# A change to a kernel

A Trainium2 kernel in raw Bass. Each change is traced through the code before it is run; then its result is given, and at the end why.

## The inputs

From the reference program:

~~~python
kernel_name = 'mk_dlrm_tower_d1_rec_r8_6bf48a'
~~~

The reference program's inputs, by name, type and shape:

~~~text
dense_ctx: float32 [512, 16]
ids: int32 [512, 39]
tbl_0: float32 [12500, 16]
tbl_1: float32 [1000, 16]
tbl_2: float32 [125000, 16]
tbl_3: float32 [1000, 16]
tbl_4: float32 [125000, 16]
tbl_5: float32 [12500, 16]
tbl_6: float32 [1000, 16]
tbl_7: float32 [125000, 16]
tbl_8: float32 [12500, 16]
tbl_9: float32 [1000, 16]
tbl_10: float32 [12500, 16]
tbl_11: float32 [125000, 16]
tbl_12: float32 [125000, 16]
tbl_13: float32 [125000, 16]
tbl_14: float32 [1250, 16]
tbl_15: float32 [1000, 16]
tbl_16: float32 [125000, 16]
tbl_17: float32 [1000, 16]
tbl_18: float32 [1250, 16]
tbl_19: float32 [12500, 16]
tbl_20: float32 [125000, 16]
tbl_21: float32 [12500, 16]
tbl_22: float32 [125000, 16]
tbl_23: float32 [125000, 16]
tbl_24: float32 [1000, 16]
tbl_25: float32 [1000, 16]
tbl_26: float32 [125000, 16]
tbl_27: float32 [1000, 16]
tbl_28: float32 [1250, 16]
tbl_29: float32 [125000, 16]
tbl_30: float32 [12500, 16]
tbl_31: float32 [125000, 16]
tbl_32: float32 [12500, 16]
tbl_33: float32 [12500, 16]
tbl_34: float32 [12500, 16]
tbl_35: float32 [125000, 16]
tbl_36: float32 [12500, 16]
tbl_37: float32 [12500, 16]
tbl_38: float32 [1000, 16]
W_top1: float32 [400, 512]
b_top1: float32 [512]
W_top2: float32 [512, 256]
b_top2: float32 [256]
W_top3: float32 [256, 1]
L0_rec_W0: float32 [128, 1521]
L0_rec_b0: float32 [128]
L0_rec_W1: float32 [128, 4992]
L0_rec_b1: float32 [128]
L0_rec_W2: float32 [128, 4992]
L0_rec_b2: float32 [128]
~~~

## The kernel

This version passes the check below. Lines that stand in the diff are not repeated here, as marked.

~~~python
import concourse.bass as bass
from concourse import mybir
from contextlib import ExitStack
FP32 = mybir.dt.float32
FP32R = mybir.dt.float32r
INT32 = mybir.dt.int32
ALU = mybir.AluOpType
ACT = mybir.ActivationFunctionType
AX = mybir.AxisListType
B, F, D, H, CTX = 512, 39, 16, 128, 16
TOP1, TOP2 = 512, 256
BLOCK_B, MACRO_B, TILE_B = 128, 32, 8
BLOCKS = B // BLOCK_B
MACROS = BLOCK_B // MACRO_B
TILES = MACRO_B // TILE_B
COLS = MACRO_B * D
SHIFTS = (F + 1) // 2
STACK = 3
ROWS = STACK * F
GROUPS = -(-SHIFTS // STACK)
SHIFT = [[k + GROUPS * i for i in range(STACK)] for k in range(GROUPS)]
GROUP_ROWS = [F * sum(s < SHIFTS for s in SHIFT[k]) for k in range(GROUPS)]
XX_ROWS = ROWS + GROUPS - 1
Z_RING = 3
QUADS = 10
# ... lines 26 to 34 stand in the diff
S_Z1 = 1
# ... lines 36 to 42 stand in the diff
C1 = TOP1 // 128
C2 = TOP2 // 128
W1_PARTS = 3
TILES_BLOCK = MACROS * TILES
CHAIN_TILE = 20
A_TILE = 5
SUM_TILE = 3
def need(engine, sem, value):
    if isinstance(value, int) and value <= 0:
        return
    engine.wait_ge(sem, value)
def build(nc, table, ids, base_d, eye_d, w0_d, w1_d, w2_d, b1_d, cols_d, wt1_d, wt2_d, ctx_d, out):
    with ExitStack() as ctx:
        def sb(name, shape, dt=FP32):
            return ctx.enter_context(nc.sbuf_tensor(name, shape, dt))
        def bank(name):
            return ctx.enter_context(nc.psum_tensor(name, [128, 512], FP32))
        def sem(name):
            return ctx.enter_context(nc.semaphore(name))
        row_of = sb("row_of", [ROWS, MACROS * BLOCKS * GATHERS], INT32)
        base = sb("base", [ROWS, MACROS * BLOCKS * GATHERS], INT32)
# ... lines 64 to 70 stand in the diff
        w2 = sb("w2", [H, F, H])
        g_all = sb("g_all", [H, GJ, BLOCK_B])
        w1_raw = g_all[:, 0:F, :].rearrange("k j h -> k (j h)")
        b1 = sb("b1", [128, H])
        cols = sb("cols", [128, C1 + 2 * C2 + 2])
        b2d = sb("b2d", [128, 1])
        wt1 = sb("wt1", [128, 3, TOP1])
        wt1c = sb("wt1c", [CTX, TOP1])
        wt2 = sb("wt2", [128, C1, TOP2])
        ctxt = sb("ctxt", [CTX, B])
        fac_a = sb("fac_a", [ROWS, 2, COLS])
# ... lines 82 to 87 stand in the diff
        x0t = sb("x0t", [128, 2, TILES, GJ])
        bd = sb("bd", [128, 2, TILES, TILE_B, GJ])
        start = sb("start", [128, 2, 3, H])
        prod = sb("prod", [128, 2, 4, 4 * H])
        parts = sb("parts", [128, 2, 8, H])
        chain = parts[:, :, 0:4, :]
        prod_sum = parts[:, :, 4:8, :].rearrange("p t a h -> p t (a h)")
        x2t = sb("x2t", [128, 2, H])
        z1 = sb("z1", [H, B])
        z2 = sb("z2", [H, BLOCK_B])
        z3 = sb("z3", [H, BLOCK_B])
        h1 = sb("h1", [128, C1, BLOCK_B])
        h2 = sb("h2", [128, C2, BLOCK_B])
        y = sb("y", [1, B])
        bt1 = [cols[:, c:c + 1] for c in range(C1)]
        bt2 = [cols[:, C1 + c:C1 + c + 1] for c in range(C2)]
        wt3 = [cols[:, C1 + C2 + c:C1 + C2 + c + 1] for c in range(C2)]
        b0 = cols[:, C1 + 2 * C2:C1 + 2 * C2 + 1]
        b2 = cols[:, C1 + 2 * C2 + 1:C1 + 2 * C2 + 2]
        p_u = [bank(f"p_u{i}") for i in range(RING)]
        p_x1 = bank("p_x1")
        p_g = bank("p_g")
        p_tower = bank("p_tower")
        idx_in = sem("idx_in")
        eye_in = sem("eye_in")
        w0_in = sem("w0_in")
        w1_in = [sem(f"w1_in{i}") for i in range(W1_PARTS)]
        w2_in = sem("w2_in")
        b1_in = sem("b1_in")
        cols_in = sem("cols_in")
# ... lines 118 to 123 stand in the diff
        w1l_made = sem("w1l_made")
        b2d_made = sem("b2d_made")
        x0_in = sem("x0_in")
        xx_in = sem("xx_in")
        xt_full = sem("xt_full")
        x0t_made = sem("x0t_made")
        a_in = [sem("a_in0"), sem("a_in1")]
        b_in = [sem(f"b_in{k}") for k in range(GROUPS)]
        z0_made = sem("z0_made")
        l0_added = sem("l0_added")
        x1f_made = sem("x1f_made")
        x1h_made = sem("x1h_made")
        x1l_made = sem("x1l_made")
        z1_made = sem("z1_made")
        bd_cleared = sem("bd_cleared")
        bd_in = [sem("bd_in0"), sem("bd_in1")]
        u_full = sem("u_full")
        a_scaled = sem("a_scaled")
        chained = sem("chained")
        summed = sem("summed")
        x2_made = sem("x2_made")
        g_full = sem("g_full")
        g_kept = sem("g_kept")
        z3_full = sem("z3_full")
        z3_made = sem("z3_made")
        h1_full = sem("h1_full")
        h1_made = sem("h1_made")
        h2_full = sem("h2_full")
        h2_made = sem("h2_made")
        y_full = sem("y_full")
        y_made = sem("y_made")
        stored = sem("stored")
        block = ctx.enter_context(nc.Block())
        def over_blocks(body):
            for n in range(BLOCKS):
# ... lines 159 to 185 stand in the diff
                                 ).then_inc(bd_in[par], 16)
            def body(n, has_prev, has_next):
                for m in range(MACROS):
                    M = n * MACROS + m
# ... lines 190 to 229 stand in the diff
                    p, m, t = tt % 2, tt // TILES, tt % TILES
                    pool.wait_ge(a_scaled, A_TILE * T + 3)
                    need(pool, x2_made, T - 1)
                    nc.gpsimd.tensor_tensor(out=prod_sum[:, p, :], in0=prod[:, p, 0, :], in1=prod[:, p, 1, :],
                                            op=ALU.add).then_inc(summed, 1)
                    for i in (2, 3):
                        pool.wait_ge(a_scaled, A_TILE * T + 2 + i)
# ... lines 237 to 259 stand in the diff
                nc.scalar.activation(x0t[:, par, :, 0:F],
# ... lines 261 to 273 stand in the diff
                act.wait_ge(g_full, T + 1)
                nc.scalar.activation(g_all[:, :, TILE_B * tt:TILE_B * (tt + 1)],
                                     p_g[:, 0:TILE_B * GJ].rearrange("h (b j) -> h j b", j=GJ),
                                     ACT.Copy).then_inc(g_kept, 1)
            def scale_quad(T, tt, q):
                p, par, t = tt % 2, (tt // TILES) % 2, tt % TILES
                act.wait_ge(u_full, QUADS * T + q + 1)
                if q == 0:
                    need(act, chained, CHAIN_TILE * (T - 2) + 4)
                    dst = start[:, p].rearrange("p a h -> p (a h)")
                else:
                    need(act, summed, SUM_TILE * (T - 2) + 3)
                    dst = prod[:, p, q // 2 - 1, :]
                u = p_u[(QUADS * tt + q) % RING]
                for i, j in enumerate(QUAD_J[q]):
                    last = nc.scalar.activation(dst[:, i * H:(i + 1) * H], u[:, i * H:(i + 1) * H], ACT.Copy,
                                                scale=x0t[:, par, t, j:j + 1])
                last.then_inc(a_scaled, 1)
            def tower_z(n):
                act.wait_ge(g_kept, TILES_BLOCK * (n + 1))
                nc.scalar.activation(z2[:], g_all[:, F, :], ACT.Copy).then_inc(z3_made, 1)
                act.wait_ge(z3_full, n + 1)
                nc.scalar.activation(z3[:], p_tower[:, 0:BLOCK_B], ACT.Identity, bias=b2d[:]).then_inc(z3_made, 1)
            def tower_h1(n, p_h1):
                act.wait_ge(h1_full, n + 1)
                for c in range(C1):
                    nc.scalar.activation(h1[:, c, :], p_h1[:, c * BLOCK_B:(c + 1) * BLOCK_B], ACT.Relu,
                                         bias=bt1[c]).then_inc(h1_made, 1)
            def tower_h2(n):
                act.wait_ge(h2_full, n + 1)
                for c in range(C2):
                    nc.scalar.activation(h2[:, c, :], p_tower[:, c * BLOCK_B:(c + 1) * BLOCK_B], ACT.Relu,
# ... lines 306 to 325 stand in the diff
                            if tt == 2:
                                need(act, z3_made, 2 * n)
                            keep_g(T - 2, (tt - 2) % TILES_BLOCK)
                        if has_prev and m == 0:
                            if s == S_Z3_OUT:
                                tower_z(n - 1)
                            if s == S_H1:
                                tower_h1(n - 1, p_tower)
                            if s == S_H2:
                                tower_h2(n - 1)
                            if s == S_Y:
# ... lines 337 to 355 stand in the diff
                keep_g(TILES_BLOCK * n + tt, tt)
            tower_z(n)
            tower_h1(n, p_u[0])
            tower_h2(n)
# ... lines 360 to 379 stand in the diff
            def chain_quad(T, tt, q):
                p, par, t = tt % 2, (tt // TILES) % 2, tt % TILES
                k = q // 2
                dve.wait_ge(u_full, QUADS * T + q + 1)
                if k == 0:
                    dve.wait_ge(a_scaled, A_TILE * T + 1)
                    need(dve, x2_made, T - 1)
                u = p_u[(QUADS * tt + q) % RING]
                for i, j in enumerate(QUAD_J[q]):
                    if k == 0:
                        add = b1[:] if i == 0 else start[:, p, i - 1, :]
                    else:
                        add = chain[:, p, i, :]
                        dve.wait_ge(chained, CHAIN_TILE * T + 4 * (k - 1) + i + 1)
                    nc.vector.scalar_tensor_tensor(
                        out=chain[:, p, i, :], in0=u[:, i * H:(i + 1) * H], scalar=x0t[:, par, t, j:j + 1],
                        in1=add, op0=ALU.mult, op1=ALU.add).then_inc(chained, 1)
            def fold_x2(T, p):
                dve.wait_ge(chained, CHAIN_TILE * (T + 1))
                dve.wait_ge(summed, SUM_TILE * (T + 1))
                need(dve, g_full, T - 1)
                nc.vector.tensor_reduce(out=x2t[:, p, :], in_=parts[:, p].rearrange("p a h -> p h a"),
                                        op=ALU.add, axis=AX.X).then_inc(x2_made, 1)
            def body(n, has_prev, has_next):
# ... lines 404 to 458 stand in the diff
                T0, q0 = divmod(QUADS * T + q - RING, QUADS)
                if T0 < 0:
                    return
                if q0 % 2 == 0:
                    pe.wait_ge(a_scaled, A_TILE * T0 + q0 // 2 + 1)
                else:
                    pe.wait_ge(chained, CHAIN_TILE * T0 + 4 * (q0 // 2 + 1))
            def quad(T, tt, q):
                par, t = (tt // TILES) % 2, tt % TILES
# ... lines 468 to 473 stand in the diff
                wl = w1l[:, js[0] * H:(js[-1] + 1) * H]
                nc.tensor.matmul(u, xh, wh, start=True, stop=False)
                nc.tensor.matmul(u, xh, wl, start=False, stop=False)
                nc.tensor.matmul(u, xl, wh, start=False, stop=True).then_inc(u_full, 1)
# ... lines 478 to 484 stand in the diff
            def tower_z3(n, j0, j1):
                if j0 == 0:
                    pe.wait_ge(g_kept, TILES_BLOCK * (n + 1))
                    pe.wait_ge(w2_in, 16)
                for j in range(j0, j1):
                    last = nc.tensor.matmul(p_tower[:, 0:BLOCK_B], w2[:, j, :], g_all[:, j, :],
                                            start=(j == 0), stop=(j == F - 1))
# ... lines 492 to 498 stand in the diff
                    nc.tensor.matmul(o, wt1[:, 0, h], z1[:, bass.ds(BLOCK_B * n, BLOCK_B)], start=(c == 0), stop=False)
                    nc.tensor.matmul(o, wt1c[:, h], ctxt[:, bass.ds(BLOCK_B * n, BLOCK_B)], start=False, stop=False)
            def tower_1_late(n, p_h1):
                pe.wait_ge(z3_made, 2 * (n + 1))
                for c in range(C1):
                    o, h = p_h1[:, c * BLOCK_B:(c + 1) * BLOCK_B], slice(c * 128, (c + 1) * 128)
                    nc.tensor.matmul(o, wt1[:, 1, h], z2[:], start=False, stop=False)
                    last = nc.tensor.matmul(o, wt1[:, 2, h], z3[:], start=False, stop=(c == C1 - 1))
                last.then_inc(h1_full, 1)
            def tower_2(n):
                for i in range(C1):
                    pe.wait_ge(h1_made, C1 * n + i + 1)
                    for c in range(C2):
                        last = nc.tensor.matmul(p_tower[:, c * BLOCK_B:(c + 1) * BLOCK_B], wt2[:, i, c * 128:(c + 1) * 128],
                                                h1[:, i, :], start=(i == 0 and c == 0),
                                                stop=(i == C1 - 1 and c == C2 - 1))
                last.then_inc(h2_full, 1)
            def tower_3(n):
                pe.wait_ge(h2_made, C2 * (n + 1))
                for i in range(C2):
# ... lines 519 to 538 stand in the diff
                            mm = (tt - 2) // TILES
                            layer2(T - 2, (tt - 2) % TILES_BLOCK, n * (MACROS // 2) + mm // 2, mm % 2)
                        if has_prev and m == 0:
                            if S_Z3 <= s < S_Z3_OUT:
                                tower_z3(n - 1, S_Z3_STEP * (s - S_Z3), min(F, S_Z3_STEP * (s - S_Z3 + 1)))
                            if s == S_H1:
                                pe.wait_ge(z3_made, 2 * n)
                                tower_1_early(n - 1, p_tower)
                                tower_1_late(n - 1, p_tower)
                            if s == S_H2:
                                pe.wait_ge(h1_made, C1 * n)
                                tower_2(n - 1)
# ... lines 551 to 562 stand in the diff
            pair = MACROS * BLOCKS // 2 - 1
            layer2(T - 1, TILES_BLOCK - 2, pair, 1)
            bank_free(T + 1, 0)
            tower_1_early(n, p_u[0])
            layer2(T, TILES_BLOCK - 1, pair, 1)
            tower_z3(n, 0, F)
            tower_1_late(n, p_u[0])
            tower_2(n)
            tower_3(n)
def kernel(**inputs):
    import numpy as np
    import concourse.bacc as bacc
    from concourse.bass_utils import run_bass_kernel_spmd
    x = {k: np.asarray(v) for k, v in inputs.items()}
    f32 = np.float32
    w0 = x["L0_rec_W0"].reshape(H, F, F)
    w0ab = np.zeros((STACK, F, 2, GROUPS, H), f32)
    for k in range(GROUPS):
        for i in range(STACK):
            a, b = (np.arange(F) - GROUPS * i) % F, (np.arange(F) + k) % F
            if SHIFT[k][i] < SHIFTS:
                w0ab[i, :, 0, k] = w0[:, a, b].T
            if 0 < SHIFT[k][i] < SHIFTS:
                w0ab[i, :, 1, k] = w0[:, b, a].T
    w0ab = w0ab.reshape(ROWS, 2 * GROUPS * H)
    w_j = {n: x[f"L0_rec_W{n}"].reshape(H, F, H).transpose(2, 1, 0).reshape(H, F * H) for n in (1, 2)}
    cols = np.concatenate([x["b_top1"].reshape(C1, 128).T, x["b_top2"].reshape(C2, 128).T,
                           x["W_top3"].reshape(C2, 128).T, x["L0_rec_b0"][:, None], x["L0_rec_b2"][:, None]], axis=1)
    sizes = [x[f"tbl_{f}"].shape[0] for f in range(F)]
    samples = np.pad(x["ids"].reshape(-1, MACRO_B, F), ((0, 0), (0, STACK * GATHERS - MACRO_B), (0, 0)))
    ids = samples.reshape(-1, STACK, GATHERS, F).transpose(1, 3, 0, 2).reshape(ROWS, -1)
    first_row = np.concatenate([[0], np.cumsum(sizes)[:-1]]).astype(np.int32)
    base = np.broadcast_to(np.tile(first_row, STACK)[:, None], ids.shape)
    arrays = {
        "table": np.concatenate([x[f"tbl_{f}"] for f in range(F)]),
        "ids": ids, "base": base,
        "eye": np.eye(2 * F, dtype=f32),
        "w0ab": w0ab, "w1": w_j[1], "w2": w_j[2],
        "b1": np.broadcast_to(x["L0_rec_b1"], (128, H)),
        "cols": cols, "wt1": x["W_top1"], "wt2": x["W_top2"], "ctx": x["dense_ctx"].T,
    }
    arrays = {k + "_in": np.ascontiguousarray(v) for k, v in arrays.items()}
    nc = bacc.Bacc("TRN2", target_bir_lowering=False, num_devices=1)
    def declare(name, a):
        return nc.dram_tensor(name, a.shape, mybir.dt.from_np(a.dtype), kind="ExternalInput").ap()
    args = [declare(name, a) for name, a in arrays.items()]
    out = nc.dram_tensor("out", (B, 1), FP32, kind="ExternalOutput").ap()
    build(nc, *args, out)
    result = run_bass_kernel_spmd(nc, [arrays], core_ids=[0])
    return result.results[0]["out"]
~~~

## The check

Each version is built for the chip and then run in the instruction-level simulator with its race detector on. The run must end, and the outputs must be finite and agree with the reference within bounds. A version can fail by a data race, a semaphore race, a deadlock, NaN or inf, wrong values, a read of memory that it has not written, or a refusal by the build. The simulator fills memory that was never written with NaN and refuses most reads of bytes that still belong to an earlier tile.

## Change 1, to the kernel above

~~~diff
--- before.py
+++ after.py
@@ -26,9 +26,19 @@
 GATHERS = -(-MACRO_B // STACK)
 GATHER_ROWS = [F * sum(c * GATHERS + g < MACRO_B for c in range(STACK)) for g in range(GATHERS)]
 STAGE_COLS = [D * min(GATHERS, MACRO_B - c * GATHERS) for c in range(STACK)]
-G_BATCH = [range(8, GATHERS), range(0, 3), range(3, 6), range(6, 8)]
-G_AHEAD = [2, 3, 3, 3]
 EMBS = 4
+FIRST_PARTS = [range(0, 3), range(3, 6), range(6, 8), range(8, GATHERS)]
+FIRST_G = [[(-((c - TILE_B * t) // STACK), -((c - TILE_B * (t + 1)) // STACK)) for c in range(STACK)]
+           for t in range(TILES)]
+FIRST_SAMPLES = [min(GATHERS, MACRO_B - c * GATHERS) for c in range(STACK)]
+REP_COLS = XX_ROWS
+F_X0, F_X0_OUT, F_PICK, F_PICK_OUT, F_XT_OUT, F_LAYER0, F_X1 = 0, 1, 3, 4, 5, 8, 9
+F_S_COLUMNS, F_S_XT = 31, 32
+F_S_PAIR = [30, 31, 32, 34, 35, 36, 37]
+F_S_ADD = [33, 34, 35, 36, 37, 38, 39]
+F_S_X1, F_S_Z1 = 39, 31
+GATHER_ORDER = [(M, g) for M in range(2, MACROS * BLOCKS) for g in range(GATHERS)]
+GATHER_QUOTA = [4] * 4 + [4, 4, 3, 3] + [3, 3, 3, 2] * (MACROS * BLOCKS - 2)
 S_COLUMNS = 2
 S_PAIR = [1 + 9 * k // 2 for k in range(GROUPS)]
 S_ADD = [s + 6 for s in S_PAIR]
@@ -36,7 +46,7 @@
 Q_X2 = 7
 Q_LAYER2 = 4
 S_Z3, S_Z3_STEP, S_Z3_OUT, S_H1, S_H2, S_Y = 15, 5, 23, 26, 31, 35
-QUAD_J = [list(range(36, 39))] + [list(range(4 * q, 4 * q + 4)) for q in range(9)]
+QUAD_J = [list(range(36, 39))] + [list(range(4 * q, 4 * q + 4)) for q in reversed(range(9))]
 SLOTS = TILES * QUADS
 RING = 5
 GJ = F + 1
@@ -64,7 +74,10 @@
         idx_all = sb("idx_all", [ROWS, MACROS * BLOCKS * GATHERS], INT32)
         emb = sb("emb", [ROWS, EMBS, GATHERS * D])
         xx = sb("xx", [XX_ROWS, 2, COLS])
-        eye = sb("eye", [2 * F, 2 * F])
+        eye = sb("eye", [ROWS, ROWS])
+        rep = sb("rep", [F, REP_COLS])
+        rep_a = sb("rep_a", [F, ROWS])
+        first_x0 = sb("first_x0", [F, COLS])
         w0 = sb("w0", [ROWS, GROUPS * H])
         w1h = sb("w1h", [H, F * H], FP32R)
         w1l = sb("w1l", [H, F * H], FP32R)
@@ -82,6 +95,7 @@
         fac_b = sb("fac_b", [ROWS, GROUPS, COLS])
         w0_parts = fac_b[:].rearrange("p k c -> p (k c)")[:, 0:2 * GROUPS * H].rearrange("p (a h) -> p a h", a=2)
         z0 = sb("z0", [ROWS, Z_RING, COLS])
+        first_z0 = z0[:].rearrange("p r c -> p (r c)")[:, 0:GROUPS * 128].rearrange("p (k c) -> p k c", c=128)
         x1f = sb("x1f", [H, COLS])
         x1h = sb("x1h", [H, 2, COLS], FP32R)
         x1l = sb("x1l", [H, 2, COLS], FP32R)
@@ -118,6 +132,23 @@
         tower_in = sem("tower_in")
         idx_made = sem("idx_made")
         gathered = [sem(f"gathered{i}") for i in range(EMBS)]
+        first_in = [sem(f"first_in{t}") for t in range(TILES)]
+        eye_cleared = sem("eye_cleared")
+        rep_in = sem("rep_in")
+        rep_a_made = sem("rep_a_made")
+        f_x0_full = sem("f_x0_full")
+        f_x0_made = sem("f_x0_made")
+        f_a_full = sem("f_a_full")
+        f_b_full = sem("f_b_full")
+        f_a_made = sem("f_a_made")
+        f_xt_full = sem("f_xt_full")
+        f_xt_made = sem("f_xt_made")
+        f_z_made = sem("f_z_made")
+        f_l0_full = sem("f_l0_full")
+        f_x1f_made = sem("f_x1f_made")
+        f_x1h_made = sem("f_x1h_made")
+        f_x1l_made = sem("f_x1l_made")
+        f_bd_in = sem("f_bd_in")
         ones_set = sem("ones_set")
         w0_summed = sem("w0_summed")
         w1h_made = sem("w1h_made")
@@ -159,27 +190,33 @@
                 body(n, n > 0, n < BLOCKS - 1)
         @block.sync
         def _(sp):
-            def spread(M, par, first=False):
+            def spread(M, par):
                 e = M % EMBS
-                sp.wait_ge(gathered[e], 16 * GATHERS * (M // EMBS + 1))
+                sp.wait_ge(gathered[e], 16 * GATHERS * (M // EMBS + (e > 0)))
                 at = 0
                 for c in range(STACK):
                     sp.dma_start(xx[0:F, par, at:at + STAGE_COLS[c]],
                                  emb[c * F:(c + 1) * F, e, 0:STAGE_COLS[c]]).then_inc(x0_in, 16)
                     at += STAGE_COLS[c]
-                sp.wait_ge(x0_in, 16 * STACK * (M + 1))
+                sp.wait_ge(x0_in, 16 * STACK * M)
                 for row in range(F, XX_ROWS, F):
                     rows = min(F, XX_ROWS - row)
                     sp.dma_start(xx[row:row + rows, par, :], xx[0:rows, par, :]).then_inc(xx_in, 16)
-                sp.wait_ge(xx_in, 16 * STACK * (M + 1))
+                sp.wait_ge(xx_in, 16 * STACK * M)
+                if M == 2:
+                    sp.wait_ge(f_z_made, 2 * TILES)
                 for i in range(STACK):
                     row = -GROUPS * i % F
                     sp.dma_start(fac_a[i * F:(i + 1) * F, par, :], xx[row:row + F, par, :]).then_inc(a_in[par], 16)
-                if first:
+                if M == 1:
                     sp.wait_ge(w0_summed, 1)
                 for k in range(GROUPS):
-                    need(sp, z0_made, GROUPS * (M - 1) + k + 1)
+                    need(sp, z0_made, GROUPS * (M - 2) + k + 1 if M > 1 else 0)
                     sp.dma_start(fac_b[0:GROUP_ROWS[k], k, :], xx[k:k + GROUP_ROWS[k], par, :]).then_inc(b_in[k], 16)
+            def place_first_bd(t, done):
+                for b in range(TILE_B):
+                    sp.dma_start(bd[b * D:(b + 1) * D, 0, t:t + 2, b, :], x0t[b * D:(b + 1) * D, 0, t:t + 2, :]
+                                 ).then_inc(done, 16)
             def place_bd(par):
                 for b in range(TILE_B):
                     sp.dma_start(bd[b * D:(b + 1) * D, par, :, b, :], x0t[b * D:(b + 1) * D, par, :, :]
@@ -190,40 +227,45 @@
                     if has_next or m < MACROS - 2:
                         spread(M + 2, m % 2)
                     elif m < MACROS - 1:
-                        sp.wait_ge(z0_made, GROUPS * (M + 2))
+                        sp.wait_ge(z0_made, GROUPS * (M + 1))
                     if has_next or m < MACROS - 1:
                         need(sp, g_full, TILES * M)
                         place_bd((m + 1) % 2)
             sp.dma_start(row_of[:], ids).then_inc(idx_in, 16)
             sp.dma_start(base[:], base_d).then_inc(idx_in, 16)
-            sp.dma_start(eye[:], eye_d).then_inc(eye_in, 16)
             sp.dma_start(fac_b[:].rearrange("p k c -> p (k c)")[:, 0:2 * GROUPS * H], w0_d).then_inc(w0_in, 16)
+            sp.dma_start(cols[:], cols_d).then_inc(cols_in, 16)
+            sp.dma_start(b1[:], b1_d).then_inc(b1_in, 16)
+            sp.wait_ge(first_in[0], 16 * len(FIRST_PARTS[0]))
             step = F * H // W1_PARTS
             for i in range(W1_PARTS):
-                sp.dma_start(w1_raw[:, i * step:(i + 1) * step], w1_d[:, i * step:(i + 1) * step]).then_inc(w1_in[i], 16)
-            sp.dma_start(cols[:], cols_d).then_inc(cols_in, 16)
-            sp.dma_start(b1[:], b1_d).then_inc(b1_in, 16)
-            spread(0, 0, first=True)
+                c = slice((W1_PARTS - 1 - i) * step, (W1_PARTS - i) * step)
+                sp.dma_start(w1_raw[:, c], w1_d[:, c]).then_inc(w1_in[i], 16)
+            sp.wait_ge(bd_cleared, 1)
+            sp.wait_ge(f_xt_made, 2)
+            place_first_bd(0, f_bd_in)
             spread(1, 1)
-            sp.wait_ge(x0t_made, 1)
-            sp.wait_ge(bd_cleared, 1)
-            place_bd(0)
+            sp.wait_ge(f_xt_made, TILES)
+            place_first_bd(2, bd_in[0])
             sp.dma_start(w2[:].rearrange("k j h -> k (j h)"), w2_d).then_inc(w2_in, 16)
             sp.dma_start(wt1[:], wt1_d[0:3 * 128, :].rearrange("(c p) n -> p c n", p=128)).then_inc(tower_in, 16)
             sp.dma_start(wt1c[:], wt1_d[3 * 128:3 * 128 + CTX, :]).then_inc(tower_in, 16)
             sp.dma_start(wt2[:], wt2_d.rearrange("(c p) n -> p c n", p=128)).then_inc(tower_in, 16)
-            sp.dma_start(ctxt[:], ctx_d).then_inc(tower_in, 16)
+            for c in range(STACK):
+                n, at = FIRST_SAMPLES[c], GATHERS * c
+                sp.dma_start(ctxt[:, c:MACRO_B:STACK], ctx_d[:, at:at + n], allow_slow_non_contiguous=True).then_inc(tower_in, 16)
+            sp.dma_start(ctxt[:, MACRO_B:B], ctx_d[:, MACRO_B:B]).then_inc(tower_in, 16)
             over_blocks(body)
             sp.wait_ge(y_made, BLOCKS)
             sp.dma_start(out.rearrange("b a -> a b"), y[:]).then_inc(stored, 16)
             sp.wait_ge(stored, 16)
         @block.gpsimd
         def _(pool):
-            def gather(M, g):
+            def gather(M, g, landed):
                 rows, e, at = GATHER_ROWS[g], M % EMBS, GATHERS * M + g
                 nc.gpsimd.indirect_dma_start(
                     out=emb[0:rows, e, g * D:(g + 1) * D], out_offset=None, in_=table,
-                    in_offset=bass.IndirectOffsetOnAxis(ap=idx_all[0:rows, at:at + 1], axis=0)).then_inc(gathered[e], 16)
+                    in_offset=bass.IndirectOffsetOnAxis(ap=idx_all[0:rows, at:at + 1], axis=0)).then_inc(landed, 16)
             def body(n, has_prev, has_next):
                 for tt in range(TILES_BLOCK):
                     T = n * TILES_BLOCK + tt
@@ -237,23 +279,43 @@
                         pool.wait_ge(summed, SUM_TILE * T + i - 1)
                         nc.gpsimd.tensor_tensor(out=prod_sum[:, p, :], in0=prod_sum[:, p, :], in1=prod[:, p, i, :],
                                                 op=ALU.add).then_inc(summed, 1)
-                    gathers = G_BATCH[t] if has_next or m < MACROS - G_AHEAD[t] else ()
-                    M = n * MACROS + m + G_AHEAD[t]
-                    if 0 in gathers:
-                        need(pool, x0_in, 16 * STACK * (M - EMBS + 1))
-                    for g in gathers:
-                        gather(M, g)
+                    at = sum(GATHER_QUOTA[:T])
+                    for M, g in GATHER_ORDER[at:at + GATHER_QUOTA[T]]:
+                        if g == 0 and M == EMBS:
+                            pool.wait_ge(f_x0_full, TILES)
+                        elif g == 0:
+                            need(pool, x0_in, 16 * STACK * (M - EMBS))
+                        gather(M, g, gathered[M % EMBS])
             pool.wait_ge(idx_made, 1)
-            for M in (0, 1):
-                for g in range(GATHERS):
-                    gather(M, g)
-            for g in range(8):
-                gather(2, g)
+            for t in range(TILES):
+                for g in FIRST_PARTS[t]:
+                    gather(0, g, first_in[t])
+            for g in range(GATHERS):
+                gather(1, g, gathered[1])
             over_blocks(body)
         @block.scalar
         def _(act):
+            def first_columns(t):
+                act.wait_ge(f_x0_full, t + 1)
+                nc.scalar.activation(first_x0[:, t * 128:(t + 1) * 128], p_x1[0:F, t * 128:(t + 1) * 128],
+                                     ACT.Copy).then_inc(f_x0_made, 1)
+            def first_factor(t):
+                act.wait_ge(f_a_full, t + 1)
+                nc.scalar.activation(fac_a[:, 0, t * 128:(t + 1) * 128], p_tower[0:ROWS, 384:512],
+                                     ACT.Copy).then_inc(f_a_made, 1)
+            def first_x0t(t):
+                act.wait_ge(f_xt_full, t + 1)
+                nc.scalar.activation(x0t[:, 0, t, 0:F], p_x1[:, t * 128:t * 128 + F], ACT.Copy).then_inc(f_xt_made, 1)
+            def first_x1(t):
+                c = slice(t * 128, (t + 1) * 128)
+                act.wait_ge(f_l0_full, t + 1)
+                nc.scalar.activation(x1f[:, c], p_x1[:, c], ACT.Identity, bias=b0).then_inc(f_x1f_made, 1)
+                act.wait_ge(f_x1f_made, t + 1)
+                nc.scalar.activation(x1h[:, 0, c], x1f[:, c], ACT.Copy).then_inc(f_x1h_made, 1)
             def evac_x0t(M, pair, par):
-                act.wait_ge(xt_full, M + 1)
+                act.wait_ge(xt_full, M)
+                if M == 2:
+                    act.wait_ge(f_bd_in, 16 * TILE_B)
                 need(act, chained, CHAIN_TILE * TILES * (M - 1))
                 need(act, a_scaled, A_TILE * TILES * (M - 1))
                 need(act, bd_in[par], 16 * TILE_B * pair)
@@ -261,13 +323,17 @@
                                      p_x1[:, 0:TILES * 2 * F].rearrange("p (t j) -> p t j", j=2 * F)[:, :, 0:F],
                                      ACT.Copy).then_inc(x0t_made, 1)
             def evac_x1(M):
-                act.wait_ge(l0_added, GROUPS * (M + 1))
-                need(act, z1_made, M)
-                need(act, x1l_made, M)
-                need(act, x1h_made, M)
+                act.wait_ge(l0_added, GROUPS * M)
+                act.wait_ge(z1_made, M)
+                if M == 1:
+                    act.wait_ge(f_x1l_made, TILES)
+                    act.wait_ge(f_x1h_made, TILES)
+                else:
+                    act.wait_ge(x1l_made, M - 1)
+                    act.wait_ge(x1h_made, M - 1)
                 nc.scalar.activation(x1f[:], p_x1[:], ACT.Identity, bias=b0).then_inc(x1f_made, 1)
             def make_x1h(M, par):
-                act.wait_ge(x1f_made, M + 1)
+                act.wait_ge(x1f_made, M)
                 need(act, u_full, SLOTS * (M - 1))
                 nc.scalar.activation(x1h[:, par, :], x1f[:], ACT.Copy).then_inc(x1h_made, 1)
             def keep_g(T, tt):
@@ -306,20 +372,35 @@
                                          bias=bt2[c]).then_inc(h2_made, 1)
             def tower_y(n):
                 act.wait_ge(y_full, n + 1)
-                nc.scalar.activation(y[0:1, bass.ds(BLOCK_B * n, BLOCK_B)], p_tower[0:1, 0:BLOCK_B],
+                at = 0
+                if n == 0:
+                    for c in range(STACK):
+                        nc.scalar.activation(y[0:1, at:at + FIRST_SAMPLES[c]], p_tower[0:1, c:MACRO_B:STACK], ACT.Copy)
+                        at += FIRST_SAMPLES[c]
+                nc.scalar.activation(y[0:1, BLOCK_B * n + at:BLOCK_B * (n + 1)], p_tower[0:1, at:BLOCK_B],
                                      ACT.Copy).then_inc(y_made, 1)
             def body(n, has_prev, has_next):
                 for m in range(MACROS):
                     M = n * MACROS + m
                     prepares = has_next or m < MACROS - 1
-                    act.wait_ge(x0t_made, M + 1)
+                    if M > 0:
+                        act.wait_ge(x0t_made, M)
                     for s in range(SLOTS):
                         tt = m * TILES + s // QUADS
                         q = s % QUADS
                         T = n * TILES_BLOCK + tt
-                        if prepares and s == S_COLUMNS:
+                        if M == 0 and tt < TILES - 1:
+                            if q == F_X0_OUT:
+                                first_columns(tt + 1)
+                            if q == F_PICK_OUT:
+                                first_factor(tt + 1)
+                            if q == F_XT_OUT:
+                                first_x0t(tt + 1)
+                            if q == F_X1:
+                                first_x1(tt + 1)
+                        if prepares and s == (F_S_XT if M == 0 else S_COLUMNS):
                             evac_x0t(M + 1, n * (MACROS // 2) + (m + 1) // 2, (m + 1) % 2)
-                        if prepares and s == S_ADD[-1]:
+                        if prepares and s == (F_S_X1 if M == 0 else S_ADD[-1]):
                             evac_x1(M + 1)
                             make_x1h(M + 1, (m + 1) % 2)
                         if q == Q_LAYER2 and (has_prev or tt > 1):
@@ -337,19 +418,31 @@
                                 tower_y(n - 1)
                         if q % 2 == 0:
                             scale_quad(T, tt, q)
-            step = F * H // W1_PARTS
-            for i in range(W1_PARTS):
+            def high_half(i):
+                c = slice((W1_PARTS - 1 - i) * F * H // W1_PARTS, (W1_PARTS - i) * F * H // W1_PARTS)
                 act.wait_ge(w1_in[i], 16)
-                nc.scalar.activation(w1h[:, i * step:(i + 1) * step], w1_raw[:, i * step:(i + 1) * step],
-                                     ACT.Copy).then_inc(w1h_made, 1)
+                nc.scalar.activation(w1h[:, c], w1_raw[:, c], ACT.Copy).then_inc(w1h_made, 1)
+            act.wait_ge(eye_cleared, 1)
+            act.dma_start(eye[0:2 * F, 0:2 * F], eye_d).then_inc(eye_in, 16)
+            act.dma_start(eye[2 * F:ROWS, 2 * F:ROWS], eye_d[0:F, 0:F]).then_inc(eye_in, 16)
+            for at in range(0, REP_COLS, F):
+                n = min(F, REP_COLS - at)
+                act.dma_start(rep[:, at:at + n], eye_d[0:F, 0:n]).then_inc(rep_in, 16)
+            act.wait_ge(rep_in, 16 * -(-REP_COLS // F))
+            for i in range(STACK):
+                at = -GROUPS * i % F
+                nc.scalar.activation(rep_a[:, i * F:(i + 1) * F], rep[:, at:at + F], ACT.Copy).then_inc(rep_a_made, 1)
             act.wait_ge(cols_in, 16)
             nc.scalar.mul(b2d[:], b2, float(D)).then_inc(b2d_made, 1)
             act.wait_ge(b2d_made, 1)
             act.wait_ge(ones_set, 1)
-            evac_x0t(0, 0, 0)
-            evac_x1(0)
-            make_x1h(0, 0)
-            act.wait_ge(w1l_made, W1_PARTS)
+            first_columns(0)
+            first_factor(0)
+            first_x0t(0)
+            high_half(0)
+            high_half(1)
+            first_x1(0)
+            high_half(2)
             over_blocks(body)
             n = BLOCKS - 1
             for tt in (TILES_BLOCK - 2, TILES_BLOCK - 1):
@@ -360,20 +453,41 @@
             tower_y(n)
         @block.vector
         def _(dve):
+            def first_products(t):
+                c = slice(t * 128, (t + 1) * 128)
+                dve.wait_ge(f_a_made, t + 1)
+                need(dve, f_l0_full, t)
+                for bank, ks in ((p_g, range(0, 4)), (p_tower, range(4, GROUPS))):
+                    n = len(ks)
+                    dve.wait_ge(f_b_full, 2 * t + (2 if ks[0] else 1))
+                    nc.vector.tensor_tensor(out=first_z0[:, ks[0]:ks[0] + n, :],
+                                            in0=bank[0:ROWS, 0:n * 128].rearrange("p (k c) -> p k c", c=128),
+                                            in1=fac_a[:, 0:1, c].to_broadcast([ROWS, n, 128]),
+                                            op=ALU.mult).then_inc(f_z_made, 1)
+            def first_x1l(t):
+                c = slice(t * 128, (t + 1) * 128)
+                dve.wait_ge(f_x1h_made, t + 1)
+                nc.vector.tensor_tensor(out=x1l[:, 0, c], in0=x1f[:, c], in1=x1h[:, 0, c].bitcast(FP32),
+                                        op=ALU.subtract).then_inc(f_x1l_made, 1)
             def product(M, pair, par, k):
                 rows = GROUP_ROWS[k]
-                dve.wait_ge(a_in[par], 16 * STACK * (pair + 1))
-                dve.wait_ge(b_in[k], 16 * (M + 1))
-                need(dve, l0_added, GROUPS * M + max(k - Z_RING + 1, 0))
+                dve.wait_ge(a_in[par], 16 * STACK * (pair + par))
+                dve.wait_ge(b_in[k], 16 * M)
+                if M == 1:
+                    dve.wait_ge(f_l0_full, TILES)
+                need(dve, l0_added, GROUPS * (M - 1) + max(k - Z_RING + 1, 0))
                 nc.vector.tensor_tensor(out=z0[0:rows, k % Z_RING, :], in0=fac_b[0:rows, k, :], in1=fac_a[0:rows, par, :],
                                         op=ALU.mult).then_inc(z0_made, 1)
             def make_x1l(M, par):
-                dve.wait_ge(x1h_made, M + 1)
+                dve.wait_ge(x1h_made, M)
                 need(dve, u_full, SLOTS * (M - 1))
                 nc.vector.tensor_tensor(out=x1l[:, par, :], in0=x1f[:], in1=x1h[:, par, :].bitcast(FP32),
                                         op=ALU.subtract).then_inc(x1l_made, 1)
             def sum_z1(M):
-                dve.wait_ge(x1f_made, M + 1)
+                if M == 0:
+                    dve.wait_ge(f_x1f_made, TILES)
+                else:
+                    dve.wait_ge(x1f_made, M)
                 nc.vector.tensor_reduce(out=z1[:, bass.ds(M * MACRO_B, MACRO_B)],
                                         in_=x1f[:].rearrange("h (b d) -> h b d", d=D),
                                         op=ALU.add, axis=AX.X).then_inc(z1_made, 1)
@@ -404,55 +518,104 @@
                 for m in range(MACROS):
                     M = n * MACROS + m
                     prepares = has_next or m < MACROS - 1
-                    dve.wait_ge(x0t_made, M + 1)
+                    if M > 0:
+                        dve.wait_ge(x0t_made, M)
+                    pairs = F_S_PAIR if M == 0 else S_PAIR
                     for s in range(SLOTS):
                         tt = m * TILES + s // QUADS
                         q = s % QUADS
                         T = n * TILES_BLOCK + tt
                         if q == Q_X2 and (has_prev or tt > 0):
                             fold_x2(T - 1, (tt + 1) % 2)
-                        if s == S_Z1:
+                        if M == 0 and q == 0:
+                            dve.wait_ge(f_xt_made, tt + 1)
+                        if s == (F_S_Z1 if M == 0 else S_Z1):
                             sum_z1(M)
+                        if M == 0 and 0 < tt and q == 0:
+                            first_x1l(tt)
+                        if M == 0 and tt < TILES - 1 and q == F_XT_OUT:
+                            first_products(tt + 1)
                         for k in range(GROUPS):
-                            if prepares and s == S_PAIR[k]:
+                            if prepares and s == pairs[k]:
                                 product(M + 1, n * (MACROS // 2) + (m + 1) // 2, (m + 1) % 2, k)
-                        if prepares and s == S_ADD[-1] + 1:
+                        if prepares and M > 0 and s == S_ADD[-1] + 1:
                             make_x1l(M + 1, (m + 1) % 2)
                         if q % 2 == 1:
                             chain_quad(T, tt, q)
+                        if M == 0 and s == F_S_X1:
+                            make_x1l(M + 1, (m + 1) % 2)
+            def low_half(i):
+                c = slice((W1_PARTS - 1 - i) * F * H // W1_PARTS, (W1_PARTS - i) * F * H // W1_PARTS)
+                dve.wait_ge(w1h_made, i + 1)
+                nc.vector.tensor_tensor(out=w1l[:, c], in0=w1_raw[:, c], in1=w1h[:, c].bitcast(FP32),
+                                        op=ALU.subtract).then_inc(w1l_made, 1)
+            nc.vector.memset(eye[:], 0.0).then_inc(eye_cleared, 1)
             dve.wait_ge(idx_in, 32)
             nc.vector.tensor_tensor(out=idx_all[:], in0=row_of[:], in1=base[:], op=ALU.add).then_inc(idx_made, 1)
+            nc.vector.memset(x0t[:], 1.0).then_inc(ones_set, 1)
             nc.vector.memset(bd[:], 0.0).then_inc(bd_cleared, 1)
-            nc.vector.memset(x0t[:], 1.0).then_inc(ones_set, 1)
             dve.wait_ge(w0_in, 16)
             nc.vector.tensor_tensor(out=w0[:], in0=w0_parts[:, 0], in1=w0_parts[:, 1], op=ALU.add).then_inc(w0_summed, 1)
-            step = F * H // W1_PARTS
-            for i in range(W1_PARTS):
-                dve.wait_ge(w1h_made, i + 1)
-                nc.vector.tensor_tensor(out=w1l[:, i * step:(i + 1) * step], in0=w1_raw[:, i * step:(i + 1) * step],
-                                        in1=w1h[:, i * step:(i + 1) * step].bitcast(FP32),
-                                        op=ALU.subtract).then_inc(w1l_made, 1)
+            first_products(0)
+            low_half(0)
+            first_x1l(0)
+            low_half(1)
+            low_half(2)
             dve.wait_ge(b1_in, 16)
-            for k in range(GROUPS):
-                product(0, 0, 0, k)
-            make_x1l(0, 0)
             over_blocks(body)
             T = TILES_BLOCK * BLOCKS - 1
             fold_x2(T, T % 2)
         @block.tensor
         def _(pe):
+            def first_x0_rows(t):
+                for i in range(t + 1):
+                    pe.wait_ge(first_in[i], 16 * len(FIRST_PARTS[i]))
+                need(pe, f_x1f_made, t)
+                o = p_x1[0:F, t * 128:(t + 1) * 128].rearrange("p (s d) -> p s d", d=D)
+                for c in range(STACK):
+                    g0, g1 = FIRST_G[t][c][0], min(FIRST_G[t][c][1], FIRST_SAMPLES[c])
+                    s0 = STACK * g0 + c - TILE_B * t
+                    last = nc.tensor.matmul(o[:, s0:TILE_B:STACK, :], eye[:, c * F:(c + 1) * F],
+                                            emb[:, 0, g0 * D:g1 * D].rearrange("p (g d) -> p g d", d=D),
+                                            start=True, stop=True)
+                last.then_inc(f_x0_full, 1)
+            def first_factors(t):
+                x0 = first_x0[:, t * 128:(t + 1) * 128]
+                pe.wait_ge(f_x0_made, t + 1)
+                need(pe, f_z_made, 2 * t)
+                nc.tensor.matmul(p_tower[0:ROWS, 384:512],
+                                 rep_a[:], x0,
+                                 start=True, stop=True).then_inc(f_a_full, 1)
+                for k in range(GROUPS):
+                    o = p_g[0:ROWS, k * 128:(k + 1) * 128] if k < 4 else p_tower[0:ROWS, (k - 4) * 128:(k - 3) * 128]
+                    last = nc.tensor.matmul(o, rep[:, k:k + ROWS], x0, start=True, stop=True)
+                    if k in (3, GROUPS - 1):
+                        last.then_inc(f_b_full, 1)
+                nc.tensor.transpose(p_x1[:, t * 128:t * 128 + F], x0, eye[0:F, 0:F]).then_inc(f_xt_full, 1)
+            def first_layer0(t):
+                pe.wait_ge(f_xt_made, t + 1)
+                for k in range(GROUPS):
+                    if k in (0, 4):
+                        pe.wait_ge(f_z_made, 2 * t + (2 if k else 1))
+                    rows = GROUP_ROWS[k]
+                    last = nc.tensor.matmul(p_x1[:, t * 128:(t + 1) * 128], w0[0:rows, k * H:(k + 1) * H],
+                                            first_z0[0:rows, k, :], start=(k == 0), stop=(k == GROUPS - 1))
+                last.then_inc(f_l0_full, 1)
             def columns_on_partitions(M, par):
-                pe.wait_ge(xx_in, 16 * STACK * (M + 1))
-                need(pe, x1f_made, M)
+                pe.wait_ge(xx_in, 16 * STACK * M)
+                if M == 1:
+                    pe.wait_ge(f_x1f_made, TILES)
+                else:
+                    pe.wait_ge(x1f_made, M - 1)
                 for t in range(TILES):
                     last = nc.tensor.transpose(p_x1[:, t * 2 * F:(t + 1) * 2 * F],
-                                               xx[0:2 * F, par, t * 128:(t + 1) * 128], eye[:])
+                                               xx[0:2 * F, par, t * 128:(t + 1) * 128], eye[0:2 * F, 0:2 * F])
                 last.then_inc(xt_full, 1)
             def add_group(M, k):
                 rows = GROUP_ROWS[k]
                 if k == 0:
-                    pe.wait_ge(x0t_made, M + 1)
-                pe.wait_ge(z0_made, GROUPS * M + k + 1)
+                    pe.wait_ge(x0t_made, M)
+                pe.wait_ge(z0_made, GROUPS * (M - 1) + k + 1)
                 nc.tensor.matmul(p_x1[:], w0[0:rows, k * H:(k + 1) * H], z0[0:rows, k % Z_RING, :],
                                  start=(k == 0), stop=(k == GROUPS - 1)).then_inc(l0_added, 1)
             def bank_free(T, q):
@@ -468,6 +631,8 @@
                 bank_free(T, q)
                 js = QUAD_J[q]
                 u = p_u[(QUADS * tt + q) % RING][:, 0:len(js) * H]
+                if T == 0:
+                    pe.wait_ge(w1l_made, W1_PARTS - js[0] * W1_PARTS // F)
                 xh = x1h[:, par, t * 128:(t + 1) * 128]
                 xl = x1l[:, par, t * 128:(t + 1) * 128]
                 wh = w1h[:, js[0] * H:(js[-1] + 1) * H]
@@ -478,7 +643,11 @@
             def layer2(T, tt, pair, par):
                 t, p = tt % TILES, tt % 2
                 pe.wait_ge(x2_made, T + 1)
-                pe.wait_ge(bd_in[par], 16 * TILE_B * (pair + 1))
+                if T < 2:
+                    pe.wait_ge(f_bd_in, 16 * TILE_B)
+                    pe.wait_ge(f_z_made, 2 * TILES)
+                else:
+                    pe.wait_ge(bd_in[par], 16 * TILE_B * (pair + 1))
                 need(pe, g_kept, T)
                 nc.tensor.matmul(p_g[:, 0:TILE_B * GJ], x2t[:, p, :], bd[:, par, t].rearrange("p b j -> p (b j)"),
                                  start=True, stop=True).then_inc(g_full, 1)
@@ -492,7 +661,7 @@
                 if j1 == F:
                     last.then_inc(z3_full, 1)
             def tower_1_early(n, p_h1):
-                pe.wait_ge(tower_in, 64)
+                pe.wait_ge(tower_in, 16 * (4 + STACK))
                 pe.wait_ge(z1_made, MACROS * (n + 1))
                 for c in range(C1):
                     o, h = p_h1[:, c * BLOCK_B:(c + 1) * BLOCK_B], slice(c * 128, (c + 1) * 128)
@@ -519,20 +688,31 @@
                     last = nc.tensor.matmul(p_tower[0:1, 0:BLOCK_B], wt3[i], h2[:, i, :], start=(i == 0), stop=(i == C2 - 1))
                 last.then_inc(y_full, 1)
             def prepare(M, par, s):
-                if s == S_COLUMNS:
+                if s == (F_S_COLUMNS if M == 1 else S_COLUMNS):
                     columns_on_partitions(M, par)
                 for k in range(GROUPS):
-                    if s == S_ADD[k]:
+                    if s == (F_S_ADD if M == 1 else S_ADD)[k]:
                         add_group(M, k)
             def body(n, has_prev, has_next):
                 for m in range(MACROS):
                     M = n * MACROS + m
-                    pe.wait_ge(x1h_made, M + 1)
-                    pe.wait_ge(x1l_made, M + 1)
+                    if M > 0:
+                        pe.wait_ge(x1h_made, M)
+                        pe.wait_ge(x1l_made, M)
                     for s in range(SLOTS):
                         tt = m * TILES + s // QUADS
                         q = s % QUADS
                         T = n * TILES_BLOCK + tt
+                        if M == 0 and q == 0:
+                            pe.wait_ge(f_x1h_made, tt + 1)
+                            pe.wait_ge(f_x1l_made, tt + 1)
+                        if M == 0 and tt < TILES - 1:
+                            if q == F_X0:
+                                first_x0_rows(tt + 1)
+                            if q == F_PICK:
+                                first_factors(tt + 1)
+                            if q == F_LAYER0:
+                                first_layer0(tt + 1)
                         if has_next or m < MACROS - 1:
                             prepare(M + 1, (m + 1) % 2, s)
                         if q == Q_LAYER2 and (has_prev or tt > 1):
@@ -551,12 +731,13 @@
                             if s == S_Y:
                                 tower_3(n - 1)
                         quad(T, tt, q)
-            pe.wait_ge(eye_in, 16)
+            pe.wait_ge(eye_in, 32)
+            pe.wait_ge(rep_in, 16 * -(-REP_COLS // F))
+            first_x0_rows(0)
+            pe.wait_ge(rep_a_made, STACK)
+            first_factors(0)
             pe.wait_ge(w0_summed, 1)
-            columns_on_partitions(0, 0)
-            for k in range(GROUPS):
-                add_group(0, k)
-            pe.wait_ge(w1l_made, W1_PARTS)
+            first_layer0(0)
             over_blocks(body)
             n = BLOCKS - 1
             T = TILES_BLOCK * BLOCKS - 1
~~~

### Trace

1. The hunks in order.
- Constants: G_BATCH goes. FIRST_PARTS, FIRST_G, F_S_* slots, GATHER_ORDER and GATHER_QUOTA come. QUAD_J is reversed after quad 0.
- Buffers: eye grows to [117,117]. rep, rep_a and first_x0 are new. first_z0 is a view of z0.
- Semaphores: first_in, rep_in and the f_* family.
- sync: spread starts at M=1, counts shift by one macro, w1 is loaded from its end, bd is placed in two halves, and ctxt is permuted.
- gpsimd: macro 0 gathers by tile, later ones by quota.
- scalar: first_columns, first_factor, first_x0t, first_x1, split high_half, permuted tower_y.
- vector: first_products, first_x1l, low_half, and shifted counts.
- tensor: first_x0_rows, first_factors and first_layer0 on p_x1, p_g and p_tower, with new body waits.

2. Sizes. F=39, so SHIFTS=20, STACK=3, GROUPS=7, ROWS=117, XX_ROWS=123, GATHERS=11. first_z0 needs 7*128=896 columns of z0's 1536. rep[:, k:k+117] with k=6 ends at 123, which is REP_COLS. The rep loop writes 39+39+39+6 columns in four DMAs, and the wait is 16*4=64. It closes.

3. QUAD_J. Quad 0 is 36..38, quad 1 is 32..35, quad 9 is 0..3. The w1l wait is 3 - js[0]*3//39: 36 gives 1, 32 gives 1, 24 gives 2, 12 gives 3, 0 gives 3. Part 0 is columns 26*H and up, so 28..31 gives 3-2=1, covered. The quad 24..27 waits for 2, covering 13 and up. The quad 12..15 waits for 3. It closes.

4. Gather quota: 16+14+14*11=184 for M=2..15. GATHER_ORDER has 14*11=154 entries, and a macro takes 11 after the first two: 16+14+14*11=184 over 16 macros, so late slices are short or empty. M=2 ends in macro 0, before spread(3) needs M=3. M=4 overwrites emb slot 0 and waits f_x0_full 4, the last reader of slot 0. spread's count for e=0 is 16*11*(M//4), and for e>0 it is one more. Both match the increments.

5. Does the mid-stream preparation deadlock? At T=2, q=4, layer2(0) on tensor waits f_z_made 8, which needs first_products(3) on vector at tt=2, q=5. That needs f_a_made 4. Scalar issues first_factor(3) at q=4 ahead of keep_g(0), because the F_PICK_OUT test stands before the Q_LAYER2 test. f_b_full 8 comes from tensor at q=3. Vector's quads 1 and 3 need u_full for quads already issued. No cycle.

6. p_x1 in the first tiles. first_x0_rows(t) needs f_x1f_made t, although the scalar read covers columns (t-1)*128 and the write covers t*128. That wait protects the whole bank. The transpose to p_x1 comes after f_x0_made t+1, and first_layer0 comes after f_xt_made t+1. The p_x1 bank is ordered against scalar throughout.

7. p_tower in first_factors(0). Tensor writes `p_tower[0:ROWS, 384:512]` and increments f_a_full to 1. Next k=0..3 write p_g, then k=4..6 write `p_tower[0:ROWS, (k - 4) * 128:(k - 3) * 128]`, columns 0:384 of the same bank. Scalar waits only `act.wait_ge(f_a_full, t + 1)`, then reads p_tower[0:117, 384:512]. Does tensor wait for f_a_made before k=4? The waits in first_factors are f_x0_made t+1 and f_z_made 2t, both before the first matmul, and nothing stands in the loop. The four p_g matmuls delay k=4 but order nothing. The Trainium skill's page on PSUM says that two engines on one bank and quadrant must be kept apart even at disjoint columns, and that guarding is by bank, not by address. Partitions 0 to 116 share all four quadrants. The scalar read and the tensor writes for k=4,5,6 are unordered in every one of the four tiles.

8. Do vector's p_tower reads add another case? first_products waits f_a_made t+1 first, so scalar is done, and the second half waits f_b_full 2t+2, so tensor has left the bank. The next tile's write waits f_z_made 2t. Those are ordered; only the pair in step 7 is open.

9. New operand: `emb[:, 0, g0 * D:g1 * D]` reads all 117 partitions. For t=3, c=0, FIRST_G is (8, 11), and c=1 also gives (8, 11). Who writes emb[78:117, 0, 160:176]? GATHER_ROWS[10] counts c with 11c+10 < 32, which is two, so gather(0, 10) writes rows 0:78. No memset of emb is in the scalar, vector or gpsimd preludes. Rows 78..116 of g=10 are unwritten, hence NaN in the simulator, and the zero entries of eye do not mask them. The matmuls for samples 30 and 31 read these unwritten rows when first_x0_rows(3) runs at tt=2.

10. Remaining places. eye's two DMAs fill the diagonal after eye_cleared, and tensor waits eye_in 32. x0t is set to 1 before scalar passes ones_set. The first bd half waits f_xt_made 2 and bd_cleared, and layer2 for T<2 waits f_bd_in 128. evac_x0t(2) also waits f_bd_in. tower_in counts 3+3+1=7 DMAs and the wait is 16*7. ctxt and y undo sample order 3g+c in the same way. product(1) waits f_l0_full 4 before it reuses z0.

11. Weighing. Two faults stand. The p_tower bank conflict between scalar's read and tensor's k=4..6 writes has no ordering semaphore and arises already in the prelude at tile 0. The unwritten emb rows are certain on every schedule, but are read only for tile 3, about twenty quads later. If bank conflicts were judged only by overlap in simulated time, the four p_g matmuls could hide the first fault and the read of the unwritten emb rows would show instead. The check counts accesses that nothing orders, bank conflicts among them, so the forecast is a data race on p_tower, with the read of the unwritten emb rows as the runner-up.

Verdict before the run: it fails with a data race (chance of passing: 4 in 100).

### Result

The version failed with a data race.

~~~text
PsumBankConflict: PSUM bank conflict (core 0): Activation READ(p_tower) and the earlier PE WRITE(p_tower) both use PSUM bank 7, partitions 0-31, and nothing orders them: the earlier instruction is PE instruction #11 and engine Activation is only synchronized with PE instructions through #4.
Prior Instruction I-7621 :  PE Matmult out=[dt.float32@p_tower_set+256:[[512, 117], [1, 128]]] in=[dt.float32@first_x0_set:[[512, 39], [1, 128]], dt.float32@rep_set+6:[[123, 39], [1, 117]]] start_tensor_calc=True stop_tensor_calc=True tile_size=(64, 128) tile_position=(0, 0)  update:S[f_b_full]++1
Current Instruction I-1748 : ACT Activation wait:S[f_a_full]>=1 out=[dt.float32@fac_a_set:[[1024, 117], [1, 128]]] in=[dt.float32@p_tower_set+384:[[512, 117], [1, 128]], 0, 1, 0] func=ActivationFunctionType.Copy  update:S[f_a_made]++1
~~~

## Trying a fix

Step 7 found this: PE #11 is the k=6 matmul at p_tower+256, while Activation's f_a_full>=1 reaches only #4, in bank 7. A repair must make PE wait for f_a_made before k=4. Step 9's unwritten emb rows need a bounded contraction too.

~~~diff
--- before.py
+++ after.py
@@ -576,6 +576,7 @@
                     g0, g1 = FIRST_G[t][c][0], min(FIRST_G[t][c][1], FIRST_SAMPLES[c])
                     s0 = STACK * g0 + c - TILE_B * t
-                    last = nc.tensor.matmul(o[:, s0:TILE_B:STACK, :], eye[:, c * F:(c + 1) * F],
-                                            emb[:, 0, g0 * D:g1 * D].rearrange("p (g d) -> p g d", d=D),
+                    rows = GATHER_ROWS[g1 - 1]
+                    last = nc.tensor.matmul(o[:, s0:TILE_B:STACK, :], eye[0:rows, c * F:(c + 1) * F],
+                                            emb[0:rows, 0, g0 * D:g1 * D].rearrange("p (g d) -> p g d", d=D),
                                             start=True, stop=True)
                 last.then_inc(f_x0_full, 1)
@@ -588,4 +589,6 @@
                                  start=True, stop=True).then_inc(f_a_full, 1)
                 for k in range(GROUPS):
+                    if k == 4:
+                        pe.wait_ge(f_a_made, t + 1)
                     o = p_g[0:ROWS, k * 128:(k + 1) * 128] if k < 4 else p_tower[0:ROWS, (k - 4) * 128:(k - 3) * 128]
                     last = nc.tensor.matmul(o, rep[:, k:k + ROWS], x0, start=True, stop=True)
~~~

The f_a_made wait puts Activation's read before all three p_tower writes of each tile. Activation reaches first_factor needing only quads that PE has already issued, so no cycle appears. The row bound is 78 only where g1 is 11, for c=0 and c=1, whose selected rows lie below 78; elsewhere it is 117. The remaining risk is another hidden race among the many shifted counts. Chance of passing: 82 in 100.

The patched version passed the check.

The run confirms that the two edits together pass; neither was tested alone, and the patched version was not run on a chip. The patch cures the race, giving up the overlap of k=4 to 6 with scalar's copy, while k=0 to 3 may still overlap it. The forecast's "needing only quads that PE has already issued" is false: `first_factor` also waits for `f_a_full`, and earlier `scale_quad` calls can wait for vector and Pool. Its "must" is too strong as well: scalar could instead wait for `f_b_full` to reach 2t+2 before its read, which orders the read after the three writes. Nor is a bounded contraction the only way with the unwritten rows, since slot 0 of `emb` could be zeroed before the gathers.

## Why change 1 failed

The rule comes from the message and from the Trainium skill's page on PSUM: two engines on one bank and quadrant need ordering, even at disjoint columns. Before the change, `xt_full` followed the last transpose, and PE's next write to `p_x1` waited for `x0t_made`.

A chip could be harmed too: when the accesses overlap, that page measured a `PSUM_COLLISION` error and mostly wrong reads. No chip run of this kernel is shown.

The trace in hindsight. The forecast before the first run was right. Step 7 decided it, with the right pair, bank and missing wait; the result confirms it at tile 0. Step 11's doubt that the four `p_g` matmuls might hide the conflict is settled: the checker went by ordering. Step 1 is wrong that all macros after 0 are gathered by quota: macro 1 is gathered whole in the prelude, and `GATHER_ORDER` starts at 2. Step 10 is wrong that `ctxt` undoes the order 3g+c: the DMAs into `ctxt` put the samples into that order, and only the writes of `y` undo it. Step 9's second fault recounts correctly, but no run reached it with the race gone and the operand still at full height. The patched version does not have it, since `GATHER_ROWS[g1 - 1]` gives 78 rows for c=0 and c=1 of tile 3, and c=2 stops at g=9, whose gather fills all 117. That a failure for reading unwritten memory would have followed is likely, not run.

To carry over. When a change packs several matmul outputs into one PSUM bank and signals after the first, check that the reader on another engine is ordered against every later PE write to that bank and quadrant, not just to its own columns. The same holds for reads and writes by any two different engines on one bank and quadrant. Where a gather fills fewer rows in its last slot, check each full-height matmul operand over it, even under zero weights.
